# A change to a kernel

A Trainium2 kernel in Tile. Each change is traced through the code before it is run; then its result is given, and at the end why.

## The inputs

The reference program's inputs, by name, type and shape:

~~~text
L0_attn_x: float32 [16, 256, 128]
L0_attn_W_theta: float32 [32, 128]
L0_attn_W_phi: float32 [32, 128]
L0_attn_W_g: float32 [128, 128]
L0_ffn_w1_w: float32 [512, 128]
L0_ffn_w1_s: float32 [512]
L0_ffn_w2_w: float32 [512, 128]
L0_ffn_w2_s: float32 [512]
L0_ffn_h1_w: float32 [512, 512]
L0_ffn_h1_s: float32 [512]
L0_ffn_h2_w: float32 [512, 512]
L0_ffn_h2_s: float32 [512]
L0_ffn_w3_w: float32 [128, 512]
L0_ffn_w3_s: float32 [128]
L1_attn_W_Q: float32 [128, 128]
L1_attn_W_K: float32 [128, 128]
L1_attn_W_V: float32 [128, 128]
L1_attn_W_O: float32 [128, 128]
L1_ffn_Wr: float32 [8, 128]
L1_ffn_A: float32 [8, 64, 128]
L1_ffn_Bw: float32 [8, 128, 64]
~~~

## The kernel

This version passes the check below.

~~~python
import math
from contextlib import ExitStack
import numpy as np
import concourse.bass as bass
import concourse.tile as tile
from concourse import mybir
from concourse.masks import make_causal_mask, make_identity
from concourse._compat import with_exitstack
F32 = mybir.dt.float32
U32 = mybir.dt.uint32
AF = mybir.ActivationFunctionType
ALU = mybir.AluOpType
AX = mybir.AxisListType
PSUM = bass.MemoryType.PSUM
P = 128
B, S, D = 16, 256, 128
NT = B * S // P
GT = 4
NG = NT // GT
EG = 4
TG = GT * P
HID = 512
KC = HID // P
LAT = 32
NH, DK = 16, 8
NE, RANK = 8, 64
EPS = 1e-5
NEG = -1e30
@with_exitstack
def macaron_kernel(ctx: ExitStack, tc: tile.TileContext, a: dict, out: bass.AP):
    nc = tc.nc
    cst = ctx.enter_context(tc.tile_pool(name="cst", bufs=1))
    lnp = ctx.enter_context(tc.tile_pool(name="lnp", bufs=2))
    act = ctx.enter_context(tc.tile_pool(name="act", bufs=2))
    att = ctx.enter_context(tc.tile_pool(name="att", bufs=2))
    prb = ctx.enter_context(tc.tile_pool(name="prb", bufs=3))
    sml = ctx.enter_context(tc.tile_pool(name="sml", bufs=3))
    ps_s = ctx.enter_context(tc.tile_pool(name="ps_s", bufs=1, space=PSUM))
    ps_f = ctx.enter_context(tc.tile_pool(name="ps_f", bufs=2, space=PSUM))
    ps_m = ctx.enter_context(tc.tile_pool(name="ps_m", bufs=1, space=PSUM))
    ps_o = ctx.enter_context(tc.tile_pool(name="ps_o", bufs=1, space=PSUM))
    x = cst.tile([P, NT, D], F32, name="x")
    xd = a["x"].rearrange("(n p) d -> p n d", p=P)
    for g in range(NG):
        nc.sync.dma_start(x[:, g * GT : (g + 1) * GT, :], xd[:, g * GT : (g + 1) * GT, :])
    def load(name, shape, src, queue):
        t = cst.tile(shape, F32, name=name)
        queue.dma_start(t, src)
        return t
    w1T = load("w1T", [P, HID], a["w1T"], nc.scalar)
    w2T = load("w2T", [P, HID], a["w2T"], nc.scalar)
    s1 = load("s1", [P, KC], a["s1"], nc.gpsimd)
    s2 = load("s2", [P, KC], a["s2"], nc.gpsimd)
    g1s = load("g1s", [P, KC], a["g1s"], nc.gpsimd)
    g2s = load("g2s", [P, KC], a["g2s"], nc.gpsimd)
    h1T = load("h1T", [P, KC, HID], a["h1T"].rearrange("(k p) o -> p k o", p=P), nc.scalar)
    h2T = load("h2T", [P, KC, HID], a["h2T"].rearrange("(k p) o -> p k o", p=P), nc.scalar)
    w3s = load("w3s", [P, KC, D], a["w3T"].rearrange("(k p) o -> p k o", p=P), nc.gpsimd)
    s3 = load("s3", [P, D], a["s3"].partition_broadcast(P), nc.gpsimd)
    wthT = load("wthT", [P, LAT], a["wthT"], nc.gpsimd)
    wpgT = load("wpgT", [P, LAT + D], a["wpgT"], nc.gpsimd)
    wrT = load("wrT", [P, NE], a["wrT"], nc.gpsimd)
    ea = load("ea", [P, KC, D], a["ea"].rearrange("(c p) h -> p c h", p=P), nc.gpsimd)
    ebT = load("ebT", [P, KC, D], a["ebT"].rearrange("(c p) h -> p c h", p=P), nc.gpsimd)
    wqk = load("wqk", [P, 2, D], a["wqk"].rearrange("d (n k) -> d n k", n=2), nc.gpsimd)
    wvT = load("wvT", [P, D], a["wvT"], nc.gpsimd)
    wo = load("wo", [P, 2, D], a["wo"].rearrange("(h p) d -> p h d", p=P), nc.gpsimd)
    cosT = load("cosT", [P, S], a["cosT"], nc.gpsimd)
    sinT = load("sinT", [P, S], a["sinT"], nc.gpsimd)
    qmask = load("qmask", [P, 2], a["qmask"], nc.gpsimd)
    kmask = load("kmask", [P, 4], a["kmask"], nc.gpsimd)
    kone = load("kone", [P, 4], a["kone"], nc.gpsimd)
    mrow = load("mrow", [P, 2], a["mrow"], nc.gpsimd)
    eid = load("eid", [P, KC], a["eid"], nc.gpsimd)
    ident = cst.tile([P, P], F32, name="ident")
    make_identity(nc, ident)
    hident = cst.tile([P, P], F32, name="hident")
    nc.gpsimd.tensor_scalar(hident, ident, 0.5, None, ALU.mult)
    causal = cst.tile([P, P], F32, name="causal")
    make_causal_mask(nc, causal, NEG)
    vms, mxs = [], []
    for i in range(2):
        vm = cst.tile([P, GT, 4, 4, 32], F32, name=f"vm{i}")
        nc.gpsimd.memset(vm, 0.0)
        for j in range(4):
            o = 8 + 16 * (j % 2)
            nc.gpsimd.memset(vm.rearrange("p t r j c -> p (t r) j c")[:, :, j, o : o + DK], 1.0)
        vms.append(vm)
        mx = cst.tile([P, 2, P], F32, name=f"mx{i}")
        nc.gpsimd.memset(mx, 0.0)
        mxs.append(mx)
    mhalf = cst.tile([P, GT], F32, name="mhalf")
    nc.gpsimd.memset(mhalf, -0.5)
    for k in range(KC):
        nc.vector.scalar_tensor_tensor(w3s[:, k, :], w3s[:, k, :], 0.5, s3, ALU.mult, ALU.mult)
    nc.gpsimd.tensor_scalar(ebT, ebT, 0.5, None, ALU.mult)
    def layernorm(g):
        st = sml.tile([P, GT, 6], F32, name="st")
        mv = sml.tile([P, GT, 2], F32, name="mv")
        for t in range(GT):
            nc.vector.bn_stats(st[:, t, :], x[:, g * GT + t, :])
        for t in range(GT):
            nc.vector.bn_aggr(mv[:, t, :], st[:, t, :])
        ve = sml.tile([P, GT], F32, name="ve")
        nc.gpsimd.tensor_scalar(ve, mv[:, :, 1], EPS, None, ALU.add)
        rstd = sml.tile([P, GT], F32, name="rstd")
        nc.gpsimd.tensor_tensor(rstd, ve, mhalf, ALU.pow)
        xn = lnp.tile([P, GT, D], F32, name="xn")
        for t in range(GT):
            nc.vector.tensor_scalar(
                xn[:, t, :], x[:, g * GT + t, :], mv[:, t, 0:1], rstd[:, t : t + 1], ALU.subtract, ALU.mult
            )
        pt = ps_o.tile([P, GT, P], F32, name="po")
        for t in range(GT):
            nc.tensor.transpose(pt[:, t, :], xn[:, t, :], ident)
        xnT = lnp.tile([P, TG], F32, name="xnT", bufs=2 * EG + 1)
        nc.vector.tensor_copy(xnT, pt.rearrange("p t n -> p (t n)"))
        return xnT
    def add_residual(g, po):
        xs = x[:, g * GT : (g + 1) * GT, :]
        nc.vector.tensor_tensor(xs, xs, po, ALU.add)
    def ffn(groups, xnT, between):
        (g,) = groups
        h = act.tile([P, KC, TG], F32, name="h")
        for c in range(KC):
            pu = ps_f.tile([P, TG], F32, name="pf")
            nc.tensor.matmul(pu, w1T[:, c * P : (c + 1) * P], xnT, start=True, stop=True)
            pw = ps_f.tile([P, TG], F32, name="pf")
            nc.tensor.matmul(pw, w2T[:, c * P : (c + 1) * P], xnT, start=True, stop=True)
            sil = act.tile([P, TG], F32, name="sil")
            nc.scalar.activation(sil, pu, AF.Silu, scale=s1[:, c : c + 1])
            nc.vector.scalar_tensor_tensor(h[:, c, :], pw, s2[:, c : c + 1], sil, ALU.mult, ALU.mult)
        for w, s in ((h1T, g1s), (h2T, g2s)):
            nh = act.tile([P, KC, TG], F32, name="h")
            for c in range(KC):
                ph = ps_f.tile([P, TG], F32, name="pf")
                for k in range(KC):
                    nc.tensor.matmul(
                        ph, w[:, k, c * P : (c + 1) * P], h[:, k, :],
                        start=(k == 0), stop=(k == KC - 1),
                    )
                nc.scalar.activation(nh[:, c, :], ph, AF.Gelu, scale=s[:, c : c + 1])
            h = nh
            if w is h1T:
                between()
        po = ps_m.tile([P, GT, D], F32, name="pm")
        for t in range(GT):
            for k in range(KC):
                nc.tensor.matmul(
                    po[:, t, :], h[:, k, t * P : (t + 1) * P], w3s[:, k, :],
                    start=(k == 0), stop=(k == KC - 1),
                )
        add_residual(g, po)
    def nonlocal_attn(groups, xnT, between):
        (g,) = groups
        big = ps_s.tile([P, 4, TG], F32, name="sc")
        for t in range(GT):
            nc.tensor.matmul(
                big[:, t // 2, (t % 2) * (LAT + D) : (t % 2 + 1) * (LAT + D)],
                xnT[:, t * P : (t + 1) * P], wpgT, start=True, stop=True,
            )
        pth = ps_m.tile([P, TG], F32, name="pm")
        nc.tensor.matmul(pth[:LAT, :], wthT, xnT, start=True, stop=True)
        pg = act.tile([P, 2, 2 * (LAT + D)], F32, name="pg")
        nc.vector.tensor_copy(pg, big[:, :2, : 2 * (LAT + D)])
        th = act.tile([LAT, TG], F32, name="th")
        nc.scalar.copy(th, pth[:LAT, :])
        pm = ps_m.tile([P, 2, D], F32, name="pm")
        for b in range(2):
            for t in range(2):
                o = t * (LAT + D)
                nc.tensor.matmul(
                    pm[:LAT, b, :], pg[:, b, o : o + LAT], pg[:, b, o + LAT : o + LAT + D],
                    start=(t == 0), stop=(t == 1),
                )
        m = act.tile([LAT, 2, D], F32, name="m")
        nc.scalar.activation(m, pm[:LAT], AF.Copy, scale=1.0 / math.sqrt(D))
        between()
        po = ps_m.tile([P, GT, D], F32, name="pm")
        for t in range(GT):
            nc.tensor.matmul(po[:, t, :], th[:, t * P : (t + 1) * P], m[:, t // 2, :], start=True, stop=True)
        add_residual(g, po)
    def gates(xnTs):
        nb = 2 * len(xnTs)
        pl = ps_m.tile([P, nb, NE], F32, name="pm")
        for n, xnT in enumerate(xnTs):
            cls = act.tile([P, 2, P], F32, name="cls")
            nc.gpsimd.tensor_copy(cls, xnT.rearrange("p (b s) -> p b s", b=2)[:, :, 0:1].to_broadcast([P, 2, P]))
            for b in range(2):
                nc.tensor.matmul(pl[:, 2 * n + b, :], cls[:, b, :], wrT, start=True, stop=True)
        lg = sml.tile([P, nb, NE], F32, name="lg")
        nc.vector.tensor_copy(lg, pl)
        mx = sml.tile([P, nb, 8], F32, name="mx")
        ix = sml.tile([P, nb, 8], U32, name="ix")
        for b in range(nb):
            nc.vector.max(mx[:, b, :], lg[:, b, :])
            nc.vector.max_index(ix[:, b, :], mx[:, b, :], lg[:, b, :])
        ixf = sml.tile([P, nb, 2], F32, name="ixf")
        nc.vector.tensor_copy(ixf, ix[:, :, 0:2])
        wt = sml.tile([P, nb, 2], F32, name="wt")
        nc.vector.tensor_tensor(wt, mx[:, :, 0:2], mx[:, :, 0:1].to_broadcast([P, nb, 2]), ALU.subtract)
        ew = sml.tile([P, nb, 2], F32, name="ew")
        nc.scalar.activation(ew, wt, AF.Exp)
        sm = sml.tile([P, nb], F32, name="sm")
        nc.vector.tensor_reduce(sm, ew, AX.X, ALU.add)
        rs = sml.tile([P, nb], F32, name="rs")
        nc.vector.reciprocal(rs, sm)
        gw = sml.tile([P, nb, 2], F32, name="gw")
        nc.vector.tensor_tensor(gw, ew, rs.unsqueeze(2).to_broadcast([P, nb, 2]), ALU.mult)
        eq = sml.tile([P, nb, 2, KC], F32, name="eq")
        flat = [P, nb * 2, KC]
        nc.vector.tensor_tensor(
            eq.rearrange("p b j c -> p (b j) c"), eid.unsqueeze(1).to_broadcast(flat),
            ixf.rearrange("p b j -> p (b j)").unsqueeze(2).to_broadcast(flat), ALU.is_equal,
        )
        ge = sml.tile([P, nb, 2, KC], F32, name="ge")
        nc.vector.tensor_tensor(
            ge.rearrange("p b j c -> p (b j) c"), eq.rearrange("p b j c -> p (b j) c"),
            gw.rearrange("p b j -> p (b j)").unsqueeze(2).to_broadcast(flat), ALU.mult,
        )
        gs = sml.tile([P, nb, KC], F32, name="gs")
        nc.vector.tensor_tensor(gs, ge[:, :, 0, :], ge[:, :, 1, :], ALU.add)
        return gs
    def experts_ahead(groups):
        xnTs = [layernorm(g) for g in groups]
        return xnTs, gates(xnTs)
    def experts(groups, ready, between):
        xnTs, gs = ready
        for n, (g, xnT) in enumerate(zip(groups, xnTs)):
            gb = act.tile([P, KC, 2, D], F32, name="gb")
            for b in range(2):
                nc.gpsimd.tensor_tensor(
                    gb[:, :, b, :], ebT, gs[:, 2 * n + b, :].unsqueeze(2).to_broadcast([P, KC, D]), ALU.mult
                )
            if n == 0:
                between()
            pw = ps_m.tile([P, 2, D], F32, name="pm")
            for c in range(KC):
                nc.tensor.matmul(
                    pw.rearrange("p b d -> p (b d)"), ea[:, c, :], gb[:, c].rearrange("p b d -> p (b d)"),
                    start=(c == 0), stop=(c == KC - 1),
                )
            we = act.tile([P, 2, D], F32, name="we")
            nc.vector.tensor_tensor(we, pw, hident.unsqueeze(1).to_broadcast([P, 2, D]), ALU.add)
            po = ps_m.tile([P, GT, D], F32, name="pm")
            for t in range(GT):
                nc.tensor.matmul(po[:, t, :], xnT[:, t * P : (t + 1) * P], we[:, t // 2, :], start=True, stop=True)
            add_residual(g, po)
    def rotary(xnT, n, dst):
        pq = ps_f.tile([P, TG], F32, name="pf")
        nc.tensor.matmul(pq, wqk[:, n, :], xnT, start=True, stop=True)
        rot = []
        for i, tab in enumerate((cosT, sinT)):
            t = att.tile([P, 2, S], F32, name=f"rot{i}", bufs=1)
            nc.vector.tensor_tensor(
                t, pq.rearrange("p (b s) -> p b s", b=2), tab.unsqueeze(1).to_broadcast([P, 2, S]), ALU.mult
            )
            rot.append(t.rearrange("p b s -> p (b s)"))
        swp = att.tile([P, TG], F32, name="swp", bufs=1)
        nc.vector.stream_shuffle(swp, rot[1], [i ^ 1 for i in range(32)])
        nc.gpsimd.tensor_tensor(dst, rot[0], swp, ALU.add)
    def attention(groups, xnT, between):
        (g,) = groups
        kT = att.tile([P, TG], F32, name="kT", bufs=1)
        qT = att.tile([P, TG], F32, name="qT", bufs=1)
        rotary(xnT, 0, qT)
        rotary(xnT, 1, kT)
        pv = ps_m.tile([P, GT, D], F32, name="pm")
        for t in range(GT):
            nc.tensor.matmul(pv[:, t, :], xnT[:, t * P : (t + 1) * P], wvT, start=True, stop=True)
        vm = vms[g % 2]
        nc.scalar.copy(
            vm.rearrange("p t r (h j) (o c) -> p (t r h) (j o) c", j=2, c=DK)[:, :, 0:7:6, :],
            pv.rearrange("p t (n j c) -> p (t n) j c", j=2, c=DK),
        )
        km = att.tile([P, 4, TG], F32, name="km")
        for j in range(4):
            nc.scalar.activation(
                km[:, j, :], kT, AF.Identity, bias=kone[:, j : j + 1], scale=kmask[:, j : j + 1]
            )
        qz = att.tile([P, 2, TG], F32, name="qz")
        for v in range(2):
            nc.vector.tensor_scalar(qz[:, v, :], qT, qmask[:, v : v + 1], None, ALU.mult)
        qm = att.tile([P, 2, TG], F32, name="qm")
        def maxima(b):
            mx = mxs[(2 * g + b) % 2]
            for j in range(4):
                sc = ps_s.tile([P, 4, TG], F32, name="sc")
                for t in range(2):
                    q0 = b * S + t * P
                    for r in range(4):
                        rows = slice(32 * r, 32 * r + 32)
                        nc.tensor.matmul(
                            sc[:, r, t * P : t * P + (t + 1) * P], qz[rows, j % 2, q0 : q0 + P],
                            km[rows, j, b * S : b * S + (t + 1) * P], start=True, stop=True,
                        )
                diag = sc[:, :, : 3 * P].rearrange("p r (n k) -> p r n k", k=P)[:, :, 0::2, :]
                for t in range(2):
                    nc.vector.tensor_tensor(
                        diag[:, :, t, :], diag[:, :, t, :], causal.unsqueeze(1).to_broadcast([P, 4, P]), ALU.add
                    )
                for t in range(2):
                    o = 8 * ((j + 1) % 4)
                    nc.vector.tensor_reduce(
                        mx[:, t, :].rearrange("p (r c) -> p r c", c=32)[:, :, o],
                        sc[:, :, t * P : t * P + (t + 1) * P], AX.X, ALU.max, negate=True,
                    )
            pt = ps_m.tile([P, 2, P], F32, name="pm")
            for t in range(2):
                nc.tensor.transpose(pt[:, t, :], mx[:, t, :], ident)
            for v in range(2):
                cols = slice(b * S, b * S + S)
                nc.vector.scalar_tensor_tensor(
                    qm[:, v, cols], pt.rearrange("p t q -> p (t q)"), mrow[:, v : v + 1], qz[:, v, cols],
                    ALU.mult, ALU.add,
                )
        def softmax(b, j):
            sc = ps_s.tile([P, 4, TG], F32, name="sc")
            for t in range(2):
                k0 = b * S + t * P
                for r in range(4):
                    rows = slice(32 * r, 32 * r + 32)
                    nc.tensor.matmul(
                        sc[:, r, t * S : t * S + S - t * P], km[rows, j, k0 : k0 + P],
                        qm[rows, j % 2, k0 : b * S + S], start=True, stop=True,
                    )
            pr = prb.tile([P, 4, 3 * P], F32, name="pr")
            nc.scalar.activation(pr, sc[:, :, : 3 * P], AF.Exp)
            diag = pr.rearrange("p r (n k) -> p r n k", k=P)[:, :, 0::2, :]
            for t in range(2):
                nc.gpsimd.affine_select(
                    out=diag[:, :, t, :], in_=diag[:, :, t, :], pattern=[[0, 4], [1, P]], compare_op=ALU.is_ge,
                    fill=0.0, base=0, channel_multiplier=-1,
                )
            return pr
        def values(b, j, pr, po):
            for t in range(2):
                for r in range(4):
                    nc.tensor.matmul(
                        po[32 * r : 32 * r + 32, j // 2, t * P :], vm[:, 2 * b + t, r, j, :],
                        pr[:, r, t * S : t * S + S - t * P],
                        start=(j % 2 == 0 and t == 0), stop=(j % 2 == 1 and t == 1),
                        skip_group_check=True,
                    )
        def output(b, po):
            den = att.tile([P, 16, 32], F32, name="den", bufs=1)
            nc.vector.transpose(den.rearrange("p n c -> p (n c)"), po.rearrange("p h q -> p (h q)"))
            rec = att.tile([P, 16, 2], F32, name="rec")
            nc.vector.reciprocal(rec, den[:, :, 8::16])
            inv = att.tile([P, 2, S], F32, name="inv", bufs=1)
            nc.vector.transpose(
                inv.rearrange("p h (n c) -> p (h n) c", c=32),
                rec.unsqueeze(3).to_broadcast([P, 16, 2, 16]),
            )
            oT = att.tile([P, 2, S], F32, name="oT")
            nc.vector.tensor_tensor(oT, po, inv, ALU.mult)
            py = ps_m.tile([P, 2, D], F32, name="pm")
            for t in range(2):
                for h in range(2):
                    nc.tensor.matmul(
                        py[:, t, :], oT[:, h, t * P : (t + 1) * P], wo[:, h, :], start=(h == 0), stop=(h == 1)
                    )
            xs = x[:, g * GT + 2 * b : g * GT + 2 * b + 2, :]
            nc.vector.tensor_tensor(xs, xs, py, ALU.add)
        maxima(0)
        maxima(1)
        between()
        for b in range(2):
            po = ps_o.tile([P, 2, S], F32, name="po")
            prs = [softmax(b, 0)]
            for j in range(4):
                if j + 1 < 4:
                    prs.append(softmax(b, j + 1))
                values(b, j, prs[j], po)
            output(b, po)
    od = out.rearrange("(n p) d -> p n d", p=P)
    def one(groups):
        return layernorm(groups[0])
    singles = [[g] for g in range(NG)]
    blocks = [list(range(g, g + EG)) for g in range(0, NG, EG)]
    stages = [
        (one, ffn, singles),
        (one, nonlocal_attn, singles),
        (one, ffn, singles),
        (experts_ahead, experts, blocks),
        (one, attention, singles),
        (experts_ahead, experts, blocks),
    ]
    tasks = [(n, prepare, body, groups) for n, (prepare, body, gs) in enumerate(stages) for groups in gs]
    ready = {0: tasks[0][1](tasks[0][3])}
    for i, (n, _, body, groups) in enumerate(tasks):
        def between():
            if i + 1 < len(tasks):
                ready[i + 1] = tasks[i + 1][1](tasks[i + 1][3])
        body(groups, ready.pop(i), between)
        if n + 1 == len(stages):
            for g in groups:
                nc.sync.dma_start(od[:, g * GT : (g + 1) * GT, :], x[:, g * GT : (g + 1) * GT, :])
def _tables():
    k = np.arange(DK // 2, dtype=np.float32)
    inv_freq = np.float32(10000.0) ** (np.float32(-2.0) * k / np.float32(DK))
    ang = (np.arange(S, dtype=np.float32)[:, None] * inv_freq.astype(np.float32)).astype(np.float32)
    f = np.arange(P)
    pair = (f % DK) // 2
    cos = np.cos(ang)[:, pair].T
    sin = np.sin(ang)[:, pair].T * np.where(f % 2 == 0, 1.0, -1.0)[:, None]
    head = f[:, None] // DK % 4
    qmask = (head % 2 == np.arange(2)[None, :]) / np.sqrt(np.float32(DK))
    kmask = head == np.arange(4)[None, :]
    kone = (head == (np.arange(4)[None, :] + 1) % 4) & (f[:, None] % DK == 0)
    mrow = head % 2 != np.arange(2)[None, :]
    eid = 2 * np.arange(KC)[None, :] + f[:, None] // RANK
    made = {"cosT": cos, "sinT": sin, "qmask": qmask, "kmask": kmask, "kone": kone, "mrow": mrow, "eid": eid}
    return {n: np.ascontiguousarray(v, dtype=np.float32) for n, v in made.items()}
def _by_half(w):
    out = np.zeros((2, 4, 2, 2, DK, D), np.float32)
    out[:, :, :, 0] = w.reshape(4, 2, 2, DK, D).transpose(1, 0, 2, 3, 4)
    return out.reshape(2 * P, D)
def _layout(i):
    cols = lambda s: s.reshape(KC, P).T
    qT, kT = i["L1_attn_W_Q"].T, i["L1_attn_W_K"].T
    return {
        "x": i["L0_attn_x"].reshape(B * S, D),
        "w1T": i["L0_ffn_w1_w"].T,
        "w2T": i["L0_ffn_w2_w"].T,
        "s1": cols(i["L0_ffn_w1_s"]),
        "s2": cols(i["L0_ffn_w2_s"]),
        "g1s": cols(i["L0_ffn_h1_s"]),
        "g2s": cols(i["L0_ffn_h2_s"]),
        "h1T": i["L0_ffn_h1_w"].T,
        "h2T": i["L0_ffn_h2_w"].T,
        "w3T": i["L0_ffn_w3_w"].T,
        "s3": i["L0_ffn_w3_s"],
        "wthT": i["L0_attn_W_theta"].T,
        "wpgT": np.concatenate([i["L0_attn_W_phi"].T, i["L0_attn_W_g"].T], axis=1),
        "wrT": i["L1_ffn_Wr"].T,
        "ea": i["L1_ffn_A"].reshape(NE * RANK, D),
        "ebT": i["L1_ffn_Bw"].transpose(0, 2, 1).reshape(NE * RANK, D),
        "wqk": np.concatenate([qT, kT], axis=1),
        "wvT": i["L1_attn_W_V"].T,
        "wo": _by_half(i["L1_attn_W_O"].T),
    }
def kernel(**inputs):
    import concourse.bacc as bacc
    from concourse.bass_utils import run_bass_kernel_spmd
    nc = bacc.Bacc("TRN2", target_bir_lowering=False, num_devices=1)
    arrays, aps = {}, {}
    laid = {**_layout({k: np.asarray(v) for k, v in inputs.items()}), **_tables()}
    for name, v in laid.items():
        v = np.ascontiguousarray(v)
        arrays[f"in_{name}_dram"] = v
        aps[name] = nc.dram_tensor(
            f"in_{name}_dram", v.shape, mybir.dt.from_np(v.dtype), kind="ExternalInput"
        ).ap()
    out = nc.dram_tensor("out_0_dram", (B * S, D), F32, kind="ExternalOutput").ap()
    with tile.TileContext(nc) as tc:
        macaron_kernel(tc, aps, out)
    r = run_bass_kernel_spmd(nc, [arrays], core_ids=[0])
    return r.results[0]["out_0_dram"].reshape(B, S, D)
~~~

## The check

Each version is built for the chip and then run in the instruction-level simulator with its race detector on. The run must end, and the outputs must be finite and agree with the reference within bounds. A version can fail by a data race, a semaphore race, a deadlock, NaN or inf, wrong values, a read of memory that it has not written, or a refusal by the build. The simulator fills memory that was never written with NaN and refuses most reads of bytes that still belong to an earlier tile. Tile gives a tile its slot at its first write; tiles of one tag take their slots in the order in which the code first writes them, while other ready work may be reordered; a deadlock over slots is found when the kernel is built. The race detector takes semaphore waits and drains, with what follows from them, as order. Queue order serves between TensorE's matmuls and transposes, except in the row-tile case below; on another engine it does not order a compute instruction's write after an earlier compute instruction's read, whatever the distance. It also counts as data races, when nothing orders them, two engines on one PSUM bank and 32-partition quadrant, reads included; two matmuls from different row tiles of one tiling mode into one bank and quadrant; and two Pool instructions in which different Q7 cores both read or both write the same 16 partitions, the cores being counted from each operand's start partition. A wait on an engine's compute instruction covers its earlier compute instructions. Most reads of SBUF or PSUM bytes last written under another tensor's name are refused, padding included.

## Change 1, to the kernel above

~~~diff
--- before.py
+++ after.py
@@ -17,7 +17,6 @@
 NT = B * S // P
 GT = 4
 NG = NT // GT
-EG = 4
 TG = GT * P
 HID = 512
 KC = HID // P
@@ -57,8 +56,9 @@
     h2T = load("h2T", [P, KC, HID], a["h2T"].rearrange("(k p) o -> p k o", p=P), nc.scalar)
     w3s = load("w3s", [P, KC, D], a["w3T"].rearrange("(k p) o -> p k o", p=P), nc.gpsimd)
     s3 = load("s3", [P, D], a["s3"].partition_broadcast(P), nc.gpsimd)
-    wthT = load("wthT", [P, LAT], a["wthT"], nc.gpsimd)
-    wpgT = load("wpgT", [P, LAT + D], a["wpgT"], nc.gpsimd)
+    wth = load("wth", [LAT, D], a["wth"], nc.gpsimd)
+    wph = load("wph", [LAT, D], a["wph"], nc.gpsimd)
+    wgT = load("wgT", [P, D], a["wgT"], nc.gpsimd)
     wrT = load("wrT", [P, NE], a["wrT"], nc.gpsimd)
     ea = load("ea", [P, KC, D], a["ea"].rearrange("(c p) h -> p c h", p=P), nc.gpsimd)
     ebT = load("ebT", [P, KC, D], a["ebT"].rearrange("(c p) h -> p c h", p=P), nc.gpsimd)
@@ -94,7 +94,11 @@
     for k in range(KC):
         nc.vector.scalar_tensor_tensor(w3s[:, k, :], w3s[:, k, :], 0.5, s3, ALU.mult, ALU.mult)
     nc.gpsimd.tensor_scalar(ebT, ebT, 0.5, None, ALU.mult)
-    def layernorm(g):
+    pn = ps_m.tile([P, D], F32, name="pm")
+    nc.tensor.matmul(pn, wph, wth, start=True, stop=True)
+    pht = cst.tile([P, D], F32, name="pht")
+    nc.vector.tensor_scalar(pht, pn, 1.0 / math.sqrt(D), None, ALU.mult)
+    def normed(g):
         st = sml.tile([P, GT, 6], F32, name="st")
         mv = sml.tile([P, GT, 2], F32, name="mv")
         for t in range(GT):
@@ -110,17 +114,25 @@
             nc.vector.tensor_scalar(
                 xn[:, t, :], x[:, g * GT + t, :], mv[:, t, 0:1], rstd[:, t : t + 1], ALU.subtract, ALU.mult
             )
-        pt = ps_o.tile([P, GT, P], F32, name="po")
+        return xn
+    def by_feature(xn):
+        pt = ps_m.tile([P, GT, P], F32, name="pm")
         for t in range(GT):
             nc.tensor.transpose(pt[:, t, :], xn[:, t, :], ident)
-        xnT = lnp.tile([P, TG], F32, name="xnT", bufs=2 * EG + 1)
+        xnT = lnp.tile([P, TG], F32, name="xnT", bufs=5)
         nc.vector.tensor_copy(xnT, pt.rearrange("p t n -> p (t n)"))
         return xnT
     def add_residual(g, po):
         xs = x[:, g * GT : (g + 1) * GT, :]
         nc.vector.tensor_tensor(xs, xs, po, ALU.add)
-    def ffn(groups, xnT, between):
-        (g,) = groups
+    xnTs = {}
+    def ahead(g):
+        xn = normed(g)
+        yield
+        xnTs[g] = by_feature(xn)
+        yield
+    def ffn(g):
+        xnT = xnTs.pop(g)
         h = act.tile([P, KC, TG], F32, name="h")
         for c in range(KC):
             pu = ps_f.tile([P, TG], F32, name="pf")
@@ -130,6 +142,7 @@
             sil = act.tile([P, TG], F32, name="sil")
             nc.scalar.activation(sil, pu, AF.Silu, scale=s1[:, c : c + 1])
             nc.vector.scalar_tensor_tensor(h[:, c, :], pw, s2[:, c : c + 1], sil, ALU.mult, ALU.mult)
+            yield
         for w, s in ((h1T, g1s), (h2T, g2s)):
             nh = act.tile([P, KC, TG], F32, name="h")
             for c in range(KC):
@@ -140,54 +153,53 @@
                         start=(k == 0), stop=(k == KC - 1),
                     )
                 nc.scalar.activation(nh[:, c, :], ph, AF.Gelu, scale=s[:, c : c + 1])
+                yield
             h = nh
-            if w is h1T:
-                between()
-        po = ps_m.tile([P, GT, D], F32, name="pm")
+        po = ps_f.tile([P, TG], F32, name="pf")
         for t in range(GT):
             for k in range(KC):
                 nc.tensor.matmul(
-                    po[:, t, :], h[:, k, t * P : (t + 1) * P], w3s[:, k, :],
+                    po[:, t * P : (t + 1) * P], h[:, k, t * P : (t + 1) * P], w3s[:, k, :],
                     start=(k == 0), stop=(k == KC - 1),
                 )
+            if t == GT - 1:
+                add_residual(g, po.rearrange("p (t d) -> p t d", d=D))
+            yield
+    def nonlocal_attn(g):
+        xn = normed(g)
+        yield
+        xnT = by_feature(xn)
+        yield
+        def product(lhs, rhs, name):
+            pp = ps_m.tile([P, 2, D], F32, name="pm")
+            for b in range(2):
+                if name == "gram":
+                    for t in range(2):
+                        n = 2 * b + t
+                        nc.tensor.matmul(pp[:, b, :], xn[:, n, :], xn[:, n, :], start=(t == 0), stop=(t == 1))
+                else:
+                    nc.tensor.matmul(pp[:, b, :], lhs[:, b, :], rhs, start=True, stop=True)
+            m = act.tile([P, 2, D], F32, name=name)
+            nc.vector.tensor_copy(m, pp)
+            return m
+        gram = product(None, None, "gram")
+        yield
+        m = product(gram, pht, "gph")
+        yield
+        m = product(m, wgT, "eff")
+        yield
+        po = ps_m.tile([P, GT, D], F32, name="pm")
+        for t in range(GT):
+            nc.tensor.matmul(po[:, t, :], xnT[:, t * P : (t + 1) * P], m[:, t // 2, :], start=True, stop=True)
         add_residual(g, po)
-    def nonlocal_attn(groups, xnT, between):
-        (g,) = groups
-        big = ps_s.tile([P, 4, TG], F32, name="sc")
-        for t in range(GT):
-            nc.tensor.matmul(
-                big[:, t // 2, (t % 2) * (LAT + D) : (t % 2 + 1) * (LAT + D)],
-                xnT[:, t * P : (t + 1) * P], wpgT, start=True, stop=True,
-            )
-        pth = ps_m.tile([P, TG], F32, name="pm")
-        nc.tensor.matmul(pth[:LAT, :], wthT, xnT, start=True, stop=True)
-        pg = act.tile([P, 2, 2 * (LAT + D)], F32, name="pg")
-        nc.vector.tensor_copy(pg, big[:, :2, : 2 * (LAT + D)])
-        th = act.tile([LAT, TG], F32, name="th")
-        nc.scalar.copy(th, pth[:LAT, :])
-        pm = ps_m.tile([P, 2, D], F32, name="pm")
+        yield
+    def gates(xnT):
+        nb = 2
+        pl = ps_m.tile([P, nb, NE], F32, name="pm")
+        cls = act.tile([P, 2, P], F32, name="cls")
+        nc.gpsimd.tensor_copy(cls, xnT.rearrange("p (b s) -> p b s", b=2)[:, :, 0:1].to_broadcast([P, 2, P]))
         for b in range(2):
-            for t in range(2):
-                o = t * (LAT + D)
-                nc.tensor.matmul(
-                    pm[:LAT, b, :], pg[:, b, o : o + LAT], pg[:, b, o + LAT : o + LAT + D],
-                    start=(t == 0), stop=(t == 1),
-                )
-        m = act.tile([LAT, 2, D], F32, name="m")
-        nc.scalar.activation(m, pm[:LAT], AF.Copy, scale=1.0 / math.sqrt(D))
-        between()
-        po = ps_m.tile([P, GT, D], F32, name="pm")
-        for t in range(GT):
-            nc.tensor.matmul(po[:, t, :], th[:, t * P : (t + 1) * P], m[:, t // 2, :], start=True, stop=True)
-        add_residual(g, po)
-    def gates(xnTs):
-        nb = 2 * len(xnTs)
-        pl = ps_m.tile([P, nb, NE], F32, name="pm")
-        for n, xnT in enumerate(xnTs):
-            cls = act.tile([P, 2, P], F32, name="cls")
-            nc.gpsimd.tensor_copy(cls, xnT.rearrange("p (b s) -> p b s", b=2)[:, :, 0:1].to_broadcast([P, 2, P]))
-            for b in range(2):
-                nc.tensor.matmul(pl[:, 2 * n + b, :], cls[:, b, :], wrT, start=True, stop=True)
+            nc.tensor.matmul(pl[:, b, :], cls[:, b, :], wrT, start=True, stop=True)
         lg = sml.tile([P, nb, NE], F32, name="lg")
         nc.vector.tensor_copy(lg, pl)
         mx = sml.tile([P, nb, 8], F32, name="mx")
@@ -221,31 +233,32 @@
         gs = sml.tile([P, nb, KC], F32, name="gs")
         nc.vector.tensor_tensor(gs, ge[:, :, 0, :], ge[:, :, 1, :], ALU.add)
         return gs
-    def experts_ahead(groups):
-        xnTs = [layernorm(g) for g in groups]
-        return xnTs, gates(xnTs)
-    def experts(groups, ready, between):
-        xnTs, gs = ready
-        for n, (g, xnT) in enumerate(zip(groups, xnTs)):
-            gb = act.tile([P, KC, 2, D], F32, name="gb")
-            for b in range(2):
-                nc.gpsimd.tensor_tensor(
-                    gb[:, :, b, :], ebT, gs[:, 2 * n + b, :].unsqueeze(2).to_broadcast([P, KC, D]), ALU.mult
-                )
-            if n == 0:
-                between()
-            pw = ps_m.tile([P, 2, D], F32, name="pm")
-            for c in range(KC):
-                nc.tensor.matmul(
-                    pw.rearrange("p b d -> p (b d)"), ea[:, c, :], gb[:, c].rearrange("p b d -> p (b d)"),
-                    start=(c == 0), stop=(c == KC - 1),
-                )
-            we = act.tile([P, 2, D], F32, name="we")
-            nc.vector.tensor_tensor(we, pw, hident.unsqueeze(1).to_broadcast([P, 2, D]), ALU.add)
-            po = ps_m.tile([P, GT, D], F32, name="pm")
-            for t in range(GT):
-                nc.tensor.matmul(po[:, t, :], xnT[:, t * P : (t + 1) * P], we[:, t // 2, :], start=True, stop=True)
-            add_residual(g, po)
+    def experts(g):
+        xn = normed(g)
+        yield
+        xnT = by_feature(xn)
+        yield
+        gs = gates(xnT)
+        gb = act.tile([P, KC, 2, D], F32, name="gb")
+        for b in range(2):
+            nc.gpsimd.tensor_tensor(
+                gb[:, :, b, :], ebT, gs[:, b, :].unsqueeze(2).to_broadcast([P, KC, D]), ALU.mult
+            )
+        yield
+        pw = ps_m.tile([P, 2, D], F32, name="pm")
+        for c in range(KC):
+            nc.tensor.matmul(
+                pw.rearrange("p b d -> p (b d)"), ea[:, c, :], gb[:, c].rearrange("p b d -> p (b d)"),
+                start=(c == 0), stop=(c == KC - 1),
+            )
+        we = act.tile([P, 2, D], F32, name="we")
+        nc.vector.tensor_tensor(we, pw, hident.unsqueeze(1).to_broadcast([P, 2, D]), ALU.add)
+        yield
+        po = ps_m.tile([P, GT, D], F32, name="pm")
+        for t in range(GT):
+            nc.tensor.matmul(po[:, t, :], xnT[:, t * P : (t + 1) * P], we[:, t // 2, :], start=True, stop=True)
+        add_residual(g, po)
+        yield
     def rotary(xnT, n, dst):
         pq = ps_f.tile([P, TG], F32, name="pf")
         nc.tensor.matmul(pq, wqk[:, n, :], xnT, start=True, stop=True)
@@ -259,12 +272,17 @@
         swp = att.tile([P, TG], F32, name="swp", bufs=1)
         nc.vector.stream_shuffle(swp, rot[1], [i ^ 1 for i in range(32)])
         nc.gpsimd.tensor_tensor(dst, rot[0], swp, ALU.add)
-    def attention(groups, xnT, between):
-        (g,) = groups
+    def attention(g):
+        xn = normed(g)
+        yield
+        xnT = by_feature(xn)
+        yield
         kT = att.tile([P, TG], F32, name="kT", bufs=1)
         qT = att.tile([P, TG], F32, name="qT", bufs=1)
         rotary(xnT, 0, qT)
+        yield
         rotary(xnT, 1, kT)
+        yield
         pv = ps_m.tile([P, GT, D], F32, name="pm")
         for t in range(GT):
             nc.tensor.matmul(pv[:, t, :], xnT[:, t * P : (t + 1) * P], wvT, start=True, stop=True)
@@ -282,6 +300,7 @@
         for v in range(2):
             nc.vector.tensor_scalar(qz[:, v, :], qT, qmask[:, v : v + 1], None, ALU.mult)
         qm = att.tile([P, 2, TG], F32, name="qm")
+        yield
         def maxima(b):
             mx = mxs[(2 * g + b) % 2]
             for j in range(4):
@@ -305,6 +324,7 @@
                         mx[:, t, :].rearrange("p (r c) -> p r c", c=32)[:, :, o],
                         sc[:, :, t * P : t * P + (t + 1) * P], AX.X, ALU.max, negate=True,
                     )
+                yield
             pt = ps_m.tile([P, 2, P], F32, name="pm")
             for t in range(2):
                 nc.tensor.transpose(pt[:, t, :], mx[:, t, :], ident)
@@ -362,40 +382,76 @@
                     )
             xs = x[:, g * GT + 2 * b : g * GT + 2 * b + 2, :]
             nc.vector.tensor_tensor(xs, xs, py, ALU.add)
-        maxima(0)
-        maxima(1)
-        between()
         for b in range(2):
+            yield from maxima(b)
             po = ps_o.tile([P, 2, S], F32, name="po")
-            prs = [softmax(b, 0)]
+            pr = softmax(b, 0)
+            yield
             for j in range(4):
-                if j + 1 < 4:
-                    prs.append(softmax(b, j + 1))
-                values(b, j, prs[j], po)
+                nxt = softmax(b, j + 1) if j + 1 < 4 else None
+                values(b, j, pr, po)
+                pr = nxt
+                if nxt is not None:
+                    yield
+            yield
             output(b, po)
+            yield
     od = out.rearrange("(n p) d -> p n d", p=P)
-    def one(groups):
-        return layernorm(groups[0])
-    singles = [[g] for g in range(NG)]
-    blocks = [list(range(g, g + EG)) for g in range(0, NG, EG)]
-    stages = [
-        (one, ffn, singles),
-        (one, nonlocal_attn, singles),
-        (one, ffn, singles),
-        (experts_ahead, experts, blocks),
-        (one, attention, singles),
-        (experts_ahead, experts, blocks),
-    ]
-    tasks = [(n, prepare, body, groups) for n, (prepare, body, gs) in enumerate(stages) for groups in gs]
-    ready = {0: tasks[0][1](tasks[0][3])}
-    for i, (n, _, body, groups) in enumerate(tasks):
-        def between():
-            if i + 1 < len(tasks):
-                ready[i + 1] = tasks[i + 1][1](tasks[i + 1][3])
-        body(groups, ready.pop(i), between)
-        if n + 1 == len(stages):
-            for g in groups:
-                nc.sync.dma_start(od[:, g * GT : (g + 1) * GT, :], x[:, g * GT : (g + 1) * GT, :])
+    def store(g):
+        nc.sync.dma_start(od[:, g * GT : (g + 1) * GT, :], x[:, g * GT : (g + 1) * GT, :])
+        yield
+    def chain(*parts):
+        for p in parts:
+            yield from p
+    slots = [(0, 0), (0, 1)]
+    for g in range(NG - 1):
+        slots += ([(0, g + 2)] if g + 2 < NG else []) + [(1, g)]
+    slots = [(0, 0), (0, 1)] + [p for g in range(NG) for p in ([(1, g)] + ([(0, g + 2)] if g + 2 < NG else []))]
+    place = {p: i for i, p in enumerate(slots)}
+    def run(gen, n=1):
+        for _ in range(n):
+            if next(gen, 0) == 0:
+                return
+    plan = [[[] for _ in range(16)] for _ in range(len(slots))]
+    tail = []
+    def at(slot, pos, gen, n=1):
+        while pos >= 16:
+            slot, pos = slot + 1, pos - 16
+        if slot < len(slots):
+            plan[slot][pos].append((gen, n))
+        else:
+            tail.append((16 * slot + pos, gen, n))
+    for g in range(NG):
+        first, second = place[0, g], place[1, g]
+        if first > 0:
+            a1 = ahead(g)
+            at(first - 1, 4, a1)
+            at(first - 1, 6, a1)
+        nl = nonlocal_attn(g)
+        for i, p in enumerate((1, 3, 4, 5, 6, 7)):
+            at(first + 1, p, nl)
+        a2 = ahead(g)
+        at(first + 1, 9, a2)
+        at(first + 1, 11, a2)
+        ex = experts(g)
+        for p in (0, 1, 2, 3, 4):
+            at(second + 1, p, ex)
+        an = attention(g)
+        for p in (5, 6, 6, 7, 7, 8, 9, 10, 11, 12, 13, 14, 15, 16, 17, 20, 21, 22, 23, 28, 29, 30, 31, 32, 33):
+            at(second + 1, p, an)
+        e2 = chain(experts(g), store(g))
+        for p in (35, 36, 37, 38, 39, 39):
+            at(second + 1, p, e2)
+    first = ahead(0)
+    run(first, 2)
+    for i, (_, g) in enumerate(slots):
+        f = ffn(g)
+        for pos in range(16):
+            run(f)
+            for gen, n in plan[i][pos]:
+                run(gen, n)
+    for _, gen, n in sorted(tail, key=lambda e: e[0]):
+        run(gen, n)
 def _tables():
     k = np.arange(DK // 2, dtype=np.float32)
     inv_freq = np.float32(10000.0) ** (np.float32(-2.0) * k / np.float32(DK))
@@ -431,8 +487,9 @@
         "h2T": i["L0_ffn_h2_w"].T,
         "w3T": i["L0_ffn_w3_w"].T,
         "s3": i["L0_ffn_w3_s"],
-        "wthT": i["L0_attn_W_theta"].T,
-        "wpgT": np.concatenate([i["L0_attn_W_phi"].T, i["L0_attn_W_g"].T], axis=1),
+        "wth": i["L0_attn_W_theta"],
+        "wph": i["L0_attn_W_phi"],
+        "wgT": i["L0_attn_W_g"].T,
         "wrT": i["L1_ffn_Wr"].T,
         "ea": i["L1_ffn_A"].reshape(NE * RANK, D),
         "ebT": i["L1_ffn_Bw"].transpose(0, 2, 1).reshape(NE * RANK, D),
~~~

### Trace

1. Diff hunks in order.
 - Constants: `EG` removed.
 - Loads: `wthT`, `wpgT` become `wth` and `wph` ([32,128]) and `wgT` ([128,128]).
 - Setup: `pn` (tag `pm`) and `pht` (cst) added.
 - `layernorm` splits into `normed` (tag `xn`, bufs 2) and `by_feature` (PSUM tag moves `po` to `pm`; `xnT` bufs 9 to 5).
 - `ahead` and the dict `xnTs` are new. `ffn` becomes a generator; its last `po` moves to tag `pf`.
 - `nonlocal_attn` is rebuilt from `gram`, `gph`, `eff`; `sc` is no longer used there.
 - `gates` and `experts` work per group.
 - `attention` becomes a generator with yields inside `maxima` and the softmax loop.
 - The driver becomes `slots`, `plan`, `at`, `tail`. Host layout follows.

2. Setup operands. `nc.tensor.matmul(pn, wph, wth, ...)` contracts over 32 partitions and gives phi^T theta, [128,128], 512 B per partition in one bank. `pht` is written by VectorE from PSUM into SBUF with the 1/sqrt(D) scale. Legal, and written before use.

3. Is the non-local algebra kept? With G the sum of xn^T xn per batch, `gph` is G^T·pht = G phi^T theta. `eff` is gph^T·wgT = theta^T phi G wgT. Then xn·eff equals the old (xn theta^T)(phi G Wg^T), scaled. Each batch half is a finished start/stop group before the next opens, so the shared bank is harmless. Values agree.

4. Driver numbers. NG is 8. `slots` is (0,0),(0,1),(1,0),(0,2),(1,1),...,(1,5),(0,7),(1,6),(1,7): 16 entries. `place[1,g]` is 2+2g for g up to 6, so 2, 4, ..., 12, 14; but `place[1,7]` is 15. The spacing is therefore 2 slots everywhere except 14 to 15, where it is 1.

5. Does `ffn` find its input? It makes 4+8+4 = 16 yields, matching 16 positions. For g=1 `a1` runs at slot 0, positions 4 and 6, before slot 1. For g=0 the non-local resumes at slot 1, positions 1,3,4,5,6,7 match its six steps; `a2` at 9 and 11 then fills `xnTs[0]` for slot 2. For g=7, non-local and `a2` are in slot 14, FFN in 15. The pop of the first entry precedes the second set. The dictionary is sound.

6. `xn` with two slots. In an even slot: non-local holds 1 to 4, `a1` 4 to 6, `a2` 9 to 11. In an odd slot: experts 0 to 1, the later experts 3 to 4, attention 5 to 6. At most two are live. `xnT`: in slot 5, `xnTs` of g=3 ends at position 3, the g=2 entry stays, with one or two others; below five.

7. `pf` during the last FFN steps. `po` holds one of two slots over positions 12 to 15. Rotary falls at positions 6 and 7, so no second user competes there.

8. Attention steps against the list `(5, 6, 6, 7, 7, 8, ...)`, 25 entries: normed, transposed, two rotaries, masks at 7; `maxima(0)` at 8 to 11; first softmax at 12; loop at 13 to 15; last values at 16; output at 17; `maxima(1)` at 20 to 23; softmax 28; loop 29 to 31; last values 32; output 33. It totals 25, so every step runs.

9. Do two attentions overlap? Usually bases are 32 apart, and 33 is below 32+5: no. For g=6 the base is slot 15, absolute 240; for g=7 it is slot 16, absolute 256. g=6 runs to 273 while g=7 starts at 261. In g=6, b=1 has softmax at 268, the loop at 269 to 271, last values at 272, output at 273. In g=7, b=0 has 256+12 = 268, then 269 to 271, 272 and 273. They coincide position for position. `tail` is sorted stably by position, so g=6 goes first at each.

10. What does that ask of `po` in `ps_o`, `bufs=1`? `values(b, 0, ...)` makes the first write, at 269, for g=6 and then for g=7. The g=7 tile needs the slot released by g=6's `output`, which reads it at 273. So no g=7 `values` can run until g=6 has issued all four of its own. Since other ready work may be reordered, that alone is no cycle: g=6's later matmuls might pass.

11. Can g=6 finish with `pr` at `bufs=3`? First writes in code order, naming tiles by group and j: 6.0, 7.0 (268); 6.1, 7.1 (269); 6.2, 7.2 (270); 6.3, 7.3 (271). A `pr` is freed only by its `values`.
 - 6.0, 7.0, 6.1 fill the three slots.
 - 6's values(0) frees 6.0; 7.1 takes it. Live: 7.0, 6.1, 7.1.
 - 6's values(1) frees 6.1; 6.2 takes it. Live: 7.0, 7.1, 6.2.
 - 6's values(2), even if moved ahead, frees 6.2; the next in order is 7.2. Live: 7.0, 7.1, 7.2.
 - 6.3 now needs a slot. All three await g=7's `values`, which await `po`, which awaits 6's `output`, which needs values(3) of 6.3.
 
 The cycle is closed. `sc` frees after each exponential, so it neither causes nor breaks it.

12. Could reordering break it? It would need 6.3 written before 7.2, against the order of tag `pr`, or 7's `po` written before 6's, against the order of tag `po`. Neither is allowed.

13. Remaining places, briefly. `mxs[(2 * g + b) % 2]` equals index b, so g=6's b=1 and g=7's b=0 use different buffers; `vms` differ by parity. `km`, `qz`, `qm` have two slots for two live attentions. `kT` and `qT` of g=6 are last read at its masks step, before 263. Space: `xnT` gives back 8 KiB, and the new `act` tiles total less than the removed ones plus that.

14. Weighing: values, operand legality and lookups hold. The overlap of the last two attentions produces a slot cycle through `po` and `pr` on every allowed order, found when the kernel is built. The forecast is a deadlock.

Verdict before the run: it deadlocks (chance of passing: 4 in 100).

### Result

The version deadlocked.

~~~text
DeadlockException: Deadlock detected!
Tile po_6217 (needed by I-6265, InstMatmult from kernel.py::359) is waiting for a slot of tag 'po' (without tag= or offset=, a tile's tag is its name) of pool 'ps_o' (bufs=1); all of that tag's slots are held by po_6198.
Tile sc_6336 (needed by I-6337, InstMatmult from kernel.py::343) is waiting for a slot of tag 'sc' (without tag= or offset=, a tile's tag is its name) of pool 'ps_s' (bufs=1); all of that tag's slots are held by sc_6315.
Tile pr_6324 (needed by I-6325, InstActivation from kernel.py::348) is waiting for a slot of tag 'pr' (without tag= or offset=, a tile's tag is its name) of pool 'prb' (bufs=3); all of that tag's slots are held by pr_6227, pr_6261, pr_6303.
If the tiles on a line above must be live at the same time, raise bufs= for their tag or give some of them another tag.
  line 513, in kernel: with tile.TileContext(nc) as tc:
~~~

## Trying a fix

Steps 9 to 11 found it. `po_6217` waits for the one `po` slot, held by `po_6198`; `pr_6324` waits behind `pr_6227`, `pr_6261` and `pr_6303`, likely group 7's; `sc_6336` queues behind `sc_6315`. `place[1, 7]` being 15 sets it off, so group 7's work must start at slot 17.

~~~diff
--- before.py
+++ after.py
@@ -423,5 +423,5 @@
             tail.append((16 * slot + pos, gen, n))
     for g in range(NG):
-        first, second = place[0, g], place[1, g]
+        first, second = place[0, g], 2 * g + 2
         if first > 0:
             a1 = ahead(g)
~~~

For groups 0 to 6 the expression equals the old place. Group 7 moves from 256 to 272: its attention starts at 277, after group 6's last `output` at 273, so `po` and `pr` are never claimed by two attentions. Its second FFN still ends at 255, and the tail sorts by position. Buffers and space stay unchanged. The spacing is now 32 throughout; what remains is a race or layout fault that the deadlock hid. Chance of passing: 88 in 100.

The patched version passed the check.

The pass confirms that removing the overlap of the two softmax parts removes the cycle; the patched version was not run on a chip. It cures the fault for the check. "group 7's work must start at slot 17" is too strong: it is enough that its softmax part follows group 6's, so the position list of `an` was another place to mend. The patch gives up the overlap of group 6's attention with group 7's `maxima(0)`, and most of that with group 7's first experts: only their steps at 272 and 273 still fall beside it.

## Why change 1 failed

The rule comes from the description of the check and the build's message: a slot is taken at a tile's first write, and tiles of one tag are first written in code order. Where the later of two interleaved bodies needs a slot that the earlier holds to its end, as with `po` here, the build gets through only if the earlier can finish with the slots that the later leaves it. Before the change, each attention body issued all its softmax and `values` steps before the next attention began.

On a chip. The build stops while the instructions are being ordered, so no program exists and nothing reaches a chip.

The trace in hindsight. The forecast of a deadlock was right. Step 11 decided it, resting on the positions in step 9 and the single `po` slot in step 10; all three hold. Step 11 also holds in saying that the scores tile does not cause the cycle.

The result settles the doubt in step 10, whether reordering lets group 6 finish. The pass of the patched version, whose only change is where group 7's late work starts, bears out the values of step 3 and shows no further fault in what steps 6, 7 and 13 looked at, in the patched order and for the simulator. No second fault appeared.

To carry over. When generators are interleaved by a position table, compute the spacing of the last entries as well as the steady one, and where two bodies coincide, fill each tag's slots in code order to see whether the earlier body can still finish.
